# A change to a kernel

A Trainium2 kernel in raw Bass. Each change is traced through the code before it is run; then its result is given, and at the end why.

## The inputs

From the reference program:

~~~python
kernel_name = 'mk_conv_seq_d4_conv_nchw1024_r4_b827c9'
~~~

The reference program's inputs, by name, type and shape:

~~~text
x: float32 [1, 256, 32, 32]
L0_conv_mask: float32 [1, 4, 8, 8]
L0_conv_w1: float32 [64, 64, 1, 1]
L0_conv_w2: float32 [64, 16, 3, 3]
L0_conv_w3: float32 [256, 16, 1, 1]
L1_conv_w1: float32 [64, 256, 1, 1]
L1_conv_gn1_scale: float32 [64]
L1_conv_gn1_bias: float32 [64]
L1_conv_w_off: float32 [27, 64, 3, 3]
L1_conv_b_off: float32 [27]
L1_conv_w2: float32 [64, 64, 3, 3]
L1_conv_gn2_scale: float32 [64]
L1_conv_gn2_bias: float32 [64]
L1_conv_w3: float32 [256, 64, 1, 1]
L1_conv_gn3_scale: float32 [256]
L1_conv_gn3_bias: float32 [256]
L2_conv_w1: float32 [64, 256, 1, 1]
L2_conv_b1: float32 [64]
L2_conv_w_off: float32 [18, 64, 3, 3]
L2_conv_b_off: float32 [18]
L2_conv_w2: float32 [64, 64, 3, 3]
L2_conv_b2: float32 [64]
L2_conv_w3: float32 [256, 64, 1, 1]
L2_conv_b3: float32 [256]
L3_conv_theta_w: float32 [16, 256]
L3_conv_theta_b: float32 [16]
L3_conv_phi_w: float32 [16, 256]
L3_conv_phi_b: float32 [16]
L3_conv_g_w: float32 [16, 256]
L3_conv_g_b: float32 [16]
L3_conv_w_w: float32 [256, 16]
L3_conv_w_b: float32 [256]
L3_conv_bn_gamma: float32 [256]
L3_conv_bn_beta: float32 [256]
~~~

## The kernel

This version passes the check below. Parts that the changes do not touch are left out, as marked.

~~~python
from contextlib import ExitStack
import concourse.bass as bass
from concourse import mybir
F32 = mybir.dt.float32
F32R = mybir.dt.float32r
I32 = mybir.dt.int32
ALU = mybir.AluOpType
ACT = mybir.ActivationFunctionType
P = 128
C = 256
CT = C // P
H = W = 32
N = H * W
HALF = N // 2
TILES = N // P
ROWS = P // W
HID = 64
TAPS = 9
DENSE = 2
GTAPS = TAPS - DENSE
PAIRS = GTAPS // 2
CHUNKS = DENSE * TILES
PARTS = [(0, 4), (4, GTAPS)]
UNITS = len(PARTS) * TILES
IDLE = [13, 6, 14, 8, 12, 8, 10, 2, 6, 2, 4, 2, 3, 3, 1, 1]
LAG = 2
BESIDE = [0, 0, 1, 1, 2, 1, 1, 2, 1, 1, 2, 1, 1, 2, 0, 0]
RESIDUAL = [1, 0, 1, 2]
AHEAD = 2
FIRST_TAP_ENDS = [sum(BESIDE[:u + 1]) >= TILES for u in range(UNITS)].index(True)
PREPARE = [(-1, -1, -1), (3, FIRST_TAP_ENDS - AHEAD, 5)]
HRING = 3
SRING = 4
CORNERS = 4
PATCH = CORNERS * HID
PW = W + 2
GROUPS0 = 4
G0 = HID // GROUPS0
D = 16
EPS = 1e-5
MAGIC = 1.5 * 2.0 ** 23
SLOT = 32
RUN = N // P
RING = 5
TPAD = H
FIRST = [("w1c", CT * G0), ("w1m", CT * GROUPS0), ("mask", 64), ("w2c", TAPS * G0),
         ("w2m", GROUPS0), ("w3c", HID), ("w3m", GROUPS0), ("ident", P)]
SECOND = [("g2", P), ("g8", P), ("base", 3 * TILES * TAPS), ("dbase", 3 * CHUNKS), ("sel", 3 * DENSE), ("ramp", W + P),
          ("b1w1", CT * HID), ("b1off", TAPS * 27), ("b1boff", 27), ("b1w2", (PAIRS + 1) * HID), ("b1wd", DENSE * HID), ("b1w3", C),
          ("gn1s", 1), ("gn1b", 1), ("gn2s", 1), ("gn2b", 1), ("gn3s", CT), ("gn3b", CT),
          ("b2w1", CT * HID), ("b2off", TAPS * 18), ("b2boff", 18), ("b2w2", (PAIRS + 1) * HID), ("b2wd", DENSE * HID), ("b2w3", C),
          ("b2b1", 1), ("b2b2", 1), ("b2b3", CT),
          ("tpgw", CT * 4 * D), ("pgb", 2 * D), ("thb", 1), ("www", C),
          ("bns", CT), ("bnb", CT)]
B_C1 = 0
B_OM = 2
B_ST = [2, 3]
B_SMALL = 3
B_OFF = 4
B_V = 0
B_D = [4, 5]
B_Y = 6
B_C3 = 4
def width(fields):
    return sum(n for _, n in fields)
def conv_chain(nc, x_in, first_in, second_in, wb_in, out):
    with ExitStack() as ctx:
        def sb(name, shape, dt=F32):
            return ctx.enter_context(nc.sbuf_tensor(name, shape, dt))
        def sem(name):
            return ctx.enter_context(nc.semaphore(name))
# ... lines 72 to 79 left out
        for tile, fields in ((first, FIRST), (second, SECOND)):
            at = 0
            for name, n in fields:
                fld[name] = tile[:, at:at + n]
                at += n
        ident = fld["ident"]
        mask_x = sb("mask_x", [HID, 8, W])
        mask = sb("mask", [P, N])
        w1bd = sb("w1bd", [P, CT, GROUPS0, G0])
        w2s = sb("w2s", [P, TAPS, 2, HID], F32R)
        w3bd = sb("w3bd", [HID, GROUPS0, HID])
        feat = sb("feat", [HID, N + RUN])
        split = sb("split", [P, PW, PW], F32R)
        offw = [sb(f"offw{b}", [P, TAPS, 4, SLOT], F32R) for b in range(2)]
        om_sb = sb("om_sb", [2 * SLOT, N])
        om_split = sb("om_split", [P, N], F32R)
        m0 = sb("m0", [P, N])
        hid = 3 * [sb("hid", [HID, N])]
        feat_t = sb("feat_t", [P, RUN + 1, HID])
        bias_pos = [sb(f"bias_pos{b}", [P, 3, TILES, TAPS]) for b in range(2)]
        pos = sb("pos", [P, 3, TILES * TAPS])
        low = sb("low", [P, 2, TILES * TAPS])
        row_y = sb("row_y", [P, TILES * TAPS])
        dist = sb("dist", [P, 2, TILES * TAPS])
        absd = sb("absd", [P, 2, 2, TILES * TAPS])
        hat = sb("hat", [P, 2, 2, TILES * TAPS])
        sig = sb("sig", [P, TILES * TAPS])
        corner_w = sb("corner_w", [P, TILES * TAPS * CORNERS])
        hat_m = sb("hat_m", [P, 2, TILES * TAPS])
        idx = [sb(f"idx{b}", [P, TILES * TAPS], I32) for b in range(2)]
        G = sb("G", [P, RING, GTAPS, PATCH])
        GW = sb("GW", [P, CORNERS, GTAPS, HID])
        GA = sb("GA", [P, 2, GTAPS, HID])
        GS = sb("GS", [P, 2, GTAPS, HID])
# ... lines 114 to 116 left out
        V = sb("V", [P, TILES, DENSE, HID])
# ... lines 118 to 125 left out
        S_own = sb("S", [P, N])
        S = [S_own[:], x0[:, 0, :], x0[:, 1, :], mask[:]]
        sT = sb("sT", [P, 2, PAIRS + 1, P])
        st = sb("st", [P, CT, 2, 6])
        mv = sb("mv", [P, CT, 2])
        gm = sb("gm", [P, CT, 2])
        var = sb("var", [P, CT])
        rstd = sb("rstd", [P, CT])
        sc = sb("sc", [P, CT])
        nb = sb("nb", [P, CT])
        zeros = sb("zeros", [P, P])
        warm = sb("warm", [TPAD, 1])
        half_neg = sb("half_neg", [P, CT])
        pgT = feat[0:2 * D]
        pg = sb("pg", [P, TILES, 2 * D])
        th = sb("th", [2 * D, N])
        mt = sb("mt", [D, D])
        at_w = sb("at_w", [D + 1, C])
        ps = ctx.enter_context(nc.psum_tensor("ps", [P, 8, 512], F32))
        table = [nc.dram_tensor(f"table{b}", (TPAD + N, PATCH), F32, kind="Internal").ap()
                 for b in range(2)]
        s_first, s_second, s_wb = sem("s_first"), sem("s_second"), sem("s_wb")
        s_x = [sem(f"s_x{t}") for t in range(CT)]
        s_zero = sem("s_zero")
        s_const = sem("s_const")
        s_wbd = sem("s_wbd")
        s_masked = sem("s_masked")
        s_low = sem("s_low")
        s_d = sem("s_d")
# ... lines 155 to 172 left out
        s_sb = sem("s_sb")
        s_tr = sem("s_tr")
        s_om = sem("s_om")
        s_ftA, s_ftD = sem("s_ftA"), sem("s_ftD")
        s_tab = [sem(f"s_tab{b}") for b in range(2)]
        s_pos, s_idx, s_dist, s_abs = sem("s_pos"), sem("s_idx"), sem("s_dist"), sem("s_abs")
        s_hat, s_sig, s_w4 = sem("s_hat"), sem("s_sig"), sem("s_w4")
        s_gather = [[[sem(f"s_gather{b}_{t}_{part}") for part in range(len(PARTS))]
                     for t in range(TILES)] for b in range(2)]
        s_gw = sem("s_gw")
# ... lines 183 to 207 left out
        block = ctx.enter_context(nc.Block())
        def half(ap, h):
            return ap[:, h * HALF:(h + 1) * HALF]
        def half_rows(h):
            return slice(1 + h * H // 2, 1 + (h + 1) * H // 2)
        def as_rows(ap):
            return ap.rearrange("p (y x) -> p y x", x=W)
        def quarter(m, h):
            return ps[:, B_C3 + 2 * m + h, :]
        def chunks_at(u):
            return range(sum(BESIDE[:u]), sum(BESIDE[:u + 1]))
        def prepared_at(u, b):
            return [(i, axis) for i in range(DENSE) for axis in range(3 - b)
                    if PREPARE[i][axis] == u]
        QUARTERS = [(h, m) for h in range(2) for m in range(CT)]
        LAST_QUARTERS = [(0, 1), (0, 0), (1, 0), (1, 1)]
        order = [(b, i, axis, h) for b in range(2) for i in range(DENSE)
                 for axis in range(0, 3 - b, 2) for h in range(2)]
        def turn(*which):
            return order.index(which) % len(B_D), order.index(which) // len(B_D)
        def table_view(tab, row, side):
            return tab[row:row + N, side * P:(side + 1) * P].rearrange("(p j) e -> p j e", j=RUN)
        def table_source():
            ap = feat_t[:, 0:RUN, :]
            return bass.AP(ap.tensor, ap.offset, [list(ap.ap[0]), [HID, RUN], [1, 2 * HID]])
        @block.sync
        def _(sp):
            sp.dma_start(first[:], first_in).then_inc(s_first, 16)
            sp.dma_start(x0[:, 1, :], x_in[1]).then_inc(s_x[1], 16)
            sp.dma_start(second[:], second_in).then_inc(s_second, 16)
            sp.dma_start(at_w[D:D + 1, :], wb_in).then_inc(s_wb, 16)
            sp.wait_ge(s_zero, 1)
            for b in range(2):
                sp.dma_start(table[b][0:TPAD, 0:P], zeros[0:TPAD]).then_inc(s_tab[b], 16)
                sp.dma_start(table[b][N:N + TPAD, P:PATCH], zeros[0:TPAD]).then_inc(s_tab[b], 16)
            for b in range(2):
                sp.wait_ge(s_ftA, b + 1)
                sp.wait_ge(s_ftD, b + 1)
                sp.dma_start(table_view(table[b], TPAD, 0), table_source()).then_inc(s_tab[b], 16)
            for h, m in QUARTERS:
                sp.wait_ge(s_yo[m], h + 1)
                sp.dma_start(half(out[m], h), half(yo[:, m, :], h)).then_inc(s_out, 16)
            sp.wait_ge(s_out, 16 * len(QUARTERS))
        @block.gpsimd
        def _(pool):
            pool.memset(zeros[:], 0.0).then_inc(s_zero, 1)
            pool.memset(split[:].bitcast(F32), 0.0).then_inc(s_const, 1)
            for b in range(2):
                pool.memset(offw[b][:].bitcast(F32), 0.0).then_inc(s_const, 1)
            pool.memset(feat[:, N:], 0.0).then_inc(s_const, 1)
            pool.memset(half_neg[:], -0.5).then_inc(s_const, 1)
            pool.memset(th[:], 1.0).then_inc(s_const, 1)
            def power(norm, p, m):
                pool.wait_ge(s_var, norm)
                pool.tensor_tensor(rstd[0:p, 0:m], var[0:p, 0:m], half_neg[0:p, 0:m],
                                   ALU.pow).then_inc(s_pow, 1)
            def gathers(b):
                pool.wait_ge(s_tab[b], 64)
                for t in range(TILES):
                    done = b * TILES + t
                    if t % (TILES // 2) == 0:
                        pool.wait_ge(s_idx, 2 * b + t // (TILES // 2) + 1)
                    if done >= RING:
                        pool.wait_ge(s_gw, len(PARTS) * (done - RING + 1))
                    for k in range(GTAPS):
                        n = t * TAPS + k
                        pool.indirect_dma_start(
                            out=G[:, done % RING, k, :], out_offset=None, in_=table[b],
                            in_offset=bass.IndirectOffsetOnAxis(ap=idx[b][:, n:n + 1], axis=0),
                        ).then_inc(s_gather[b][t][int(k >= PARTS[1][0])], 16)
            power(1, HID, 1)
            gathers(0)
            power(2, HID, 1)
            power(3, P, CT)
            gathers(1)
            power(4, P, CT)
        @block.vector
        def _(dve):
            steps = [0]
            bias_steps = [0]
            def then(ins):
                steps[0] += 1
                ins.then_inc(s_d, 1)
                dve.wait_ge(s_d, steps[0])
            def channel_stats(norm, p, m):
                for i in range(m):
                    then(dve.bn_aggr(mv[0:p, i, :], st[0:p, i, :, :].rearrange("p a b -> p (a b)")))
                for i in range(m):
                    ins = dve.scalar_tensor_tensor(out=mv[0:p, i, 1:2], in0=mv[0:p, i, 0:1],
                                                   scalar=mv[0:p, i, 0:1], in1=mv[0:p, i, 1:2],
                                                   op0=ALU.mult, op1=ALU.add)
                    ins.then_inc(s_mv, 1) if i == m - 1 else then(ins)
            def scale_bias(norm, p, m, mean, gamma, beta):
                then(dve.tensor_scalar(nb[0:p, 0:m], mean, -1.0, None, ALU.mult))
                dve.wait_ge(s_pow, norm)
                then(dve.tensor_tensor(sc[0:p, 0:m], rstd[0:p, 0:m], gamma, ALU.mult))
                for i in range(m):
                    dve.scalar_tensor_tensor(out=nb[0:p, i:i + 1], in0=nb[0:p, i:i + 1],
                                             scalar=sc[0:p, i:i + 1], in1=beta[:, i:i + 1],
                                             op0=ALU.mult, op1=ALU.add).then_inc(s_sb, 1)
                bias_steps[0] += m
                dve.wait_ge(s_sb, bias_steps[0])
            def group_norm(norm, p, m, gamma, beta):
                dve.wait_ge(s_gm, norm)
                then(dve.tensor_copy(gm[0:p, 0:m, :],
                                     ps[0:p, B_OM, 0:2 * m].rearrange("p (m s) -> p m s", s=2)))
                for i in range(m):
                    then(dve.scalar_tensor_tensor(out=var[0:p, i:i + 1], in0=gm[0:p, i, 0:1],
                                                  scalar=gm[0:p, i, 0:1], in1=gm[0:p, i, 1:2],
                                                  op0=ALU.mult, op1=ALU.subtract))
                dve.tensor_scalar(var[0:p, 0:m], var[0:p, 0:m], -1.0, EPS, ALU.mult,
                                  ALU.add).then_inc(s_var, 1)
                scale_bias(norm, p, m, gm[0:p, 0:m, 0], gamma, beta)
# ... lines 321 to 357 left out
            dve.tensor_copy(sel[:].rearrange("p d a q -> p (d a) q"),
                            fld["sel"][:, :, None].to_broadcast([P, 3 * DENSE, P])).then_inc(s_sel, 1)
            dve.tensor_copy(ramp[:], fld["ramp"][0:1, :]).then_inc(s_sel, 1)
            dbase = fld["dbase"].rearrange("p (a d t) -> p a d t", a=3, d=DENSE)
            def offset_operands(b):
                bo = fld[f"b{b + 1}boff"].rearrange("p (a k) -> p a k", k=TAPS)
                dve.tensor_tensor(dbias[b][:, 0:3 - b], dbase[:, 0:3 - b],
                                  bo[:, 0:3 - b, GTAPS:, None].to_broadcast([P, 3 - b, DENSE, TILES]),
                                  ALU.add).then_inc(s_dbias, 1)
                n = (3 - b) * TAPS
                for a in range(3 - b):
                    dve.tensor_tensor(bias_pos[b][:, a], base[:, a],
                                      bo[:, a, None, :].to_broadcast([P, TILES, TAPS]),
                                      ALU.add).then_inc(s_bpos, 1)
                w = fld[f"b{b + 1}off"].rearrange("p (t o) -> p t o", o=n)
                then(dve.tensor_copy(offw[b][:, :, 0, 0:n], w))
                dve.tensor_tensor(offw[b][:, :, 1, 0:n], w, offw[b][:, :, 0, 0:n].bitcast(F32),
                                  ALU.subtract).then_inc(s_offw, 1)
            offset_operands(0)
            for h in range(2):
                dve.wait_ge(s_low, h + 1)
                then(dve.tensor_tensor(half(m0[0:HID], h), ps[0:HID, B_OM + h, :],
                                       half(m0[0:HID], h), ALU.add))
                dve.scalar_tensor_tensor(out=half(hid[0], h), in0=half(m0[0:HID], h), scalar=0.0,
                                         in1=half(mask[0:HID], h), op0=ALU.max,
                                         op1=ALU.mult).then_inc(s_hid[0], 1)
            for q, (h, m) in enumerate(QUARTERS):
                if m:
                    dve.wait_ge(s_c3[0], q + 1)
                    dve.tensor_scalar(half(x1[:, m, :], h), quarter(m, h), 0.0, None,
                                      ALU.max).then_inc(s_xd[0], 1)
            offset_operands(1)
            def split_image(b):
                for h in range(2):
                    rows = slice(1 + h * H // 2, 1 + (h + 1) * H // 2)
                    src = as_rows(half(feat, h))
                    dve.wait_ge(s_pad[b], h + 1)
                    hi = split[0:HID, rows, 1:1 + W]
                    dve.tensor_copy(hi, src).then_inc(s_hi[b], 1)
                    dve.wait_ge(s_hi[b], h + 1)
                    dve.tensor_tensor(split[HID:P, rows, 1:1 + W], src, hi.bitcast(F32),
                                      ALU.subtract).then_inc(s_lo[b], 1)
            def sampling(b):
                axes = 3 - b
                dve.wait_ge(s_tr, b + 1)
                dve.tensor_copy(feat_t[:, RUN, :], ps[:, B_C1 + 1, 0:HID]).then_inc(s_ftD, 1)
                if b:
                    dve.wait_ge(s_w4, 1)
                if not b:
                    dve.wait_ge(s_bpos, 5)
                for h in range(2):
                    om = (ps[:, B_OM + h, 0:TILES * SLOT]
                          .rearrange("p (t s o) -> p t s o", s=2, o=SLOT))
                    tiles = slice(h * TILES // 2, (h + 1) * TILES // 2)
                    n = slice(h * TILES // 2 * TAPS, (h + 1) * TILES // 2 * TAPS)
                    dve.wait_ge(s_om, 2 * b + h + 1)
                    out_pos = pos[:, 0:axes, n].rearrange("p a (t k) -> p t a k", k=TAPS)
                    for part, other in enumerate((bias_pos[b][:, 0:axes, tiles]
                                                  .rearrange("p a t k -> p t a k"), out_pos)):
                        dve.tensor_tensor(
                            out_pos,
                            om[:, :, part, 0:axes * TAPS].rearrange("p t (a k) -> p t a k", k=TAPS),
                            other, ALU.add).then_inc(s_pos, 1)
                        dve.wait_ge(s_pos, 4 * b + 2 * h + part + 1)
                    then(dve.tensor_scalar(low[:, :, n], pos[:, 0:2, n], -0.5, 0.0, ALU.add, ALU.max))
                    then(dve.tensor_scalar(low[:, :, n], low[:, :, n], MAGIC, MAGIC + W - 2,
                                           ALU.add, ALU.min))
                    then(dve.tensor_scalar(row_y[:, n], low[:, 1, n], MAGIC - TPAD // W, float(W),
                                           ALU.subtract, ALU.mult))
                    dve.scalar_tensor_tensor(out=idx[b][:, n], in0=low[:, 0, n], scalar=MAGIC,
                                             in1=row_y[:, n], op0=ALU.subtract,
                                             op1=ALU.add).then_inc(s_idx, 1)
                for h in range(2):
                    dve.wait_ge(s_omhi, 2 * b + h + 1)
                    dve.tensor_tensor(half(om_split[2 * SLOT:], h), half(om_sb, h),
                                      half(om_split[0:2 * SLOT], h).bitcast(F32),
                                      ALU.subtract).then_inc(s_omlo, 1)
                dve.scalar_tensor_tensor(out=dist[:], in0=low[:], scalar=MAGIC, in1=pos[:, 0:2],
                                         op0=ALU.subtract, op1=ALU.subtract).then_inc(s_dist, 1)
                dve.wait_ge(s_hat, b + 1)
                hy = hat[:, :, 1, :]
                if b == 0:
                    dve.wait_ge(s_sig, 1)
                    then(dve.tensor_tensor(hat_m[:], hat[:, :, 1, :],
                                           sig[:, None, :].to_broadcast([P, 2, TILES * TAPS]), ALU.mult))
                    hy = hat_m[:]
                w4 = corner_w[:].rearrange("p (n y x) -> p n y x", x=2, y=2)
                hx = hat[:, :, 0, :]
                dve.tensor_tensor(
                    w4, hx.rearrange("p r n -> p n r")[:, :, None, :].to_broadcast([P, TILES * TAPS, 2, 2]),
                    hy.rearrange("p r n -> p n r")[:, :, :, None].to_broadcast([P, TILES * TAPS, 2, 2]),
                    ALU.mult).then_inc(s_w4, 1)
                dve.wait_ge(s_w4, b + 1)
            def modulate(i):
                dve.wait_ge(s_hx, i + 1)
                for h in range(2):
                    n, count = turn(0, i, 2, h)
                    dve.wait_ge(s_free[n], count + 1)
                dve.tensor_tensor(hat_x[:, i], hat_x[:, i], mod_x[:], ALU.mult).then_inc(s_hxm, 1)
                dve.wait_ge(s_hxm, i + 1)
            def hidden_stats(h):
                dve.wait_ge(s_c2[1], h + 1)
                then(dve.bn_stats(st[0:HID, 0, h, :], ps[0:HID, B_C1 + h, :]))
            def weigh(b):
                for h in range(2):
# ... lines 463 to 465 left out
                def product(c):
                    cd = b * CHUNKS + c
                    if c % TILES == 0:
                        if b == 0:
                            modulate(c // TILES)
                        else:
                            dve.wait_ge(s_hx, DENSE + c // TILES + 1)
                    dve.wait_ge(s_hy, cd + 1)
                    if cd >= SRING:
                        dve.wait_ge(s_dense, cd - SRING + 1)
                    dve.tensor_tensor(S[cd % SRING], hat_y[cd % HRING], hat_x[:, c // TILES],
                                      ALU.mult).then_inc(s_S, 1)
                for u in range(UNITS):
                    if u == UNITS - 1 and not b:
                        hidden_stats(0)
                    chunks = list(chunks_at(u + 1))
                    t, part = divmod(u, len(PARTS))
                    k0, k1 = PARTS[part]
                    done = b * UNITS + u
                    w = corner_w[:, (t * TAPS + k0) * CORNERS:(t * TAPS + k1) * CORNERS]
                    dve.wait_ge(s_gather[b][t][part], 16 * (k1 - k0))
                    if done >= 2:
                        dve.wait_ge(s_gs, done - 1)
                    dve.tensor_tensor(
                        GW[:, :, k0:k1].rearrange("p c k e -> p k c e"),
                        G[:, (b * TILES + t) % RING, k0:k1].rearrange("p k (c e) -> p k c e", e=HID),
                        w.rearrange("p (k c) -> p k c", c=CORNERS)[:, :, :, None]
                        .to_broadcast([P, k1 - k0, CORNERS, HID]), ALU.mult).then_inc(s_gw, 1)
                    if chunks:
                        product(chunks.pop(0))
# ... lines 496 to 533 left out
            for h in range(2):
                dve.wait_ge(s_pgm, h + 1)
                tiles = slice(h * TILES // 2, (h + 1) * TILES // 2)
                dve.tensor_tensor(pg[:, tiles], ps[:, B_OM + h, 0:TILES * D]
                                  .rearrange("p (t e) -> p t e", e=2 * D),
                                  fld["pgb"][:, None, :].to_broadcast([P, TILES // 2, 2 * D]),
                                  ALU.add).then_inc(s_pg, 1)
            dve.wait_ge(s_mtm, 1)
            dve.tensor_scalar(mt[:], ps[0:D, B_SMALL, 0:D], 1.0 / N, None, ALU.mult).then_inc(s_mt, 1)
            dve.wait_ge(s_atm, 1)
            dve.tensor_copy(at_w[0:D, :], ps[0:D, B_SMALL, 0:C]).then_inc(s_at, 1)
            for q, (h, m) in enumerate(QUARTERS):
                dve.wait_ge(s_wy, q + 1)
                then(dve.bn_stats(st[:, m, h, :], quarter(m, h)))
            for m in range(CT):
                then(dve.bn_aggr(mv[:, m, :], st[:, m, :, :].rearrange("p a b -> p (a b)")))
            dve.tensor_scalar(var[:], mv[:, :, 1], EPS, None, ALU.add).then_inc(s_var, 1)
            scale_bias(4, P, CT, mv[:, :, 0], fld["bns"], fld["bnb"])
            for h in range(2):
                dve.scalar_tensor_tensor(out=half(yo[:, 1, :], h), in0=quarter(1, h),
                                         scalar=sc[:, 1:2], in1=half(x3[:, 1, :], h),
                                         op0=ALU.mult, op1=ALU.add).then_inc(s_finD, 1)
                dve.wait_ge(s_finA, h + 1)
                dve.tensor_tensor(half(yo[:, 0, :], h), half(yo[:, 0, :], h), half(x3[:, 0, :], h),
                                  ALU.add).then_inc(s_yo[0], 1)
        @block.scalar
        def _(act):
            act.dma_start(x0[:, 0, :], x_in[0]).then_inc(s_x[0], 16)
            act.wait_ge(s_zero, 1)
            act.activation(warm[:], zeros[0:TPAD, 0:1], ACT.Sigmoid)
            act.wait_ge(s_const, 1)
            for h in range(2):
                act.wait_ge(s_masked, h + 1)
                act.activation(split[0:HID, half_rows(h), 1:1 + W], as_rows(half(m0[0:HID], h)),
                               ACT.Copy).then_inc(s_hi[0], 1)
            for h in range(2):
                act.wait_ge(s_c2[0], h + 1)
                act.activation(half(m0[0:HID], h), ps[HID:P, B_OM + h, :], ACT.Copy).then_inc(s_low, 1)
            for q, (h, m) in enumerate(QUARTERS):
                if not m:
                    act.wait_ge(s_c3[0], q + 1)
                    act.activation(half(x1[:, m, :], h), quarter(m, h), ACT.Relu).then_inc(s_xa[0], 1)
            def features(b, scale, bias):
                for h in range(2):
                    act.wait_ge(s_c1[b], h + 1)
                    act.activation(half(feat, h), ps[0:HID, B_C1 + h, :], ACT.Relu,
                                   scale=scale, bias=bias).then_inc(s_pad[b], 1)
            def sampling(b):
                act.wait_ge(s_tr, b + 1)
                act.activation(feat_t[:, 0:RUN, :], ps[:, B_C1, :].rearrange("p (j e) -> p j e", e=HID),
                               ACT.Copy).then_inc(s_ftA, 1)
                act.wait_ge(s_ftA, b + 1)
                act.wait_ge(s_ftD, b + 1)
                act.dma_start(table_view(table[b], 0, 1), table_source()).then_inc(s_tab[b], 16)
                for h in range(2):
                    act.wait_ge(s_omc, 2 * b + h + 1)
                    act.activation(half(om_sb, h), ps[0:2 * SLOT, B_OFF + h, :],
                                   ACT.Copy).then_inc(s_omA, 1)
                for h in range(2):
                    act.wait_ge(s_omA, 2 * b + h + 1)
                    act.activation(half(om_split[0:2 * SLOT], h), half(om_sb, h),
                                   ACT.Copy).then_inc(s_omhi, 1)
                if b == 0:
                    act.wait_ge(s_pos, 4)
                    act.activation(sig[:], pos[:, 2], ACT.Sigmoid).then_inc(s_sig, 1)
                act.wait_ge(s_dist, b + 1)
                for r in range(2):
                    act.activation(absd[:, r], dist[:], ACT.Abs, bias=float(r)).then_inc(s_abs, 1)
                act.wait_ge(s_abs, 2 * b + 2)
                act.activation(hat[:], absd[:], ACT.Relu, scale=-1.0, bias=1.0).then_inc(s_hat, 1)
# ... lines 604 to 618 left out
            def prepare_modulation(b, i):
                if i:
                    act.wait_ge(s_hxm, i)
                for h in range(2):
                    n, count = turn(b, i, 2, h)
                    act.wait_ge(s_full[n], count + 1)
                    act.activation(half(mod_x, h), ps[:, B_D[n], :], ACT.Sigmoid,
                                   bias=dbias[b][:, 2, i, 0:1]).then_inc(s_free[n], 1)
            def prepare(b, u):
                for i, axis in prepared_at(u, b):
                    if axis == 0:
                        prepare_x(b, i)
                    if axis == 2:
                        prepare_modulation(b, i)
# ... lines 633 to 645 left out
            def hidden(h):
                act.wait_ge(s_c2[2], h + 1)
                act.activation(half(hid[2], h), ps[0:HID, B_C1 + h, :], ACT.Relu,
                               bias=fld["b2b2"][0:HID]).then_inc(s_hid[2], 1)
            def result(h):
                act.wait_ge(s_c3[2], LAST_QUARTERS.index((h, 0)) + 1)
                act.activation(half(x3[:, 0, :], h), quarter(0, h), ACT.Relu,
                               bias=fld["b2b3"][:, 0:1]).then_inc(s_xa[2], 1)
            def phi_g(h):
                act.wait_ge(s_tpg, h + 1)
                act.activation(half(pgT, h), ps[2 * D:4 * D, B_C1 + h, :], ACT.Copy).then_inc(s_pgT, 1)
            def samples(b):
                act.wait_ge(s_dbias, 2)
# ... lines 659 to 677 left out
            for q, (h, m) in enumerate(QUARTERS):
                act.wait_ge(s_t[1], q + 1)
                act.activation(half(x2[:, m, :], h), half(x2[:, m, :], h), ACT.Relu,
                               bias=nb[:, m:m + 1]).then_inc(s_xd[1] if m else s_xa[1], 1)
            features(2, 1.0, fld["b2b1"][0:HID])
            sampling(1)
# ... lines 684 to 689 left out
            for h in range(2):
                act.activation(half(th[0:D], h), ps[0:D, B_C1 + h, :], ACT.Identity,
                               bias=fld["thb"][0:D]).then_inc(s_th, 1)
            act.wait_ge(s_sb, 1 + 1 + CT + CT)
            for h in range(2):
# ... lines 695 to 697 left out
                act.activation(half(yo[:, 1, :], h), half(yo[:, 1, :], h), ACT.Identity,
                               bias=nb[:, 1:2]).then_inc(s_yo[1], 1)
        @block.tensor
        def _(pe):
            def keep_clock(bank, n, operand=ident):
                for _ in range(n):
                    pe.matmul(ps[:, bank, 0:P], operand, operand, start=True, stop=True)
            def conv1(b, weights, src, ready):
                m = weights.shape[2]
                for h in range(2):
                    for t in range(CT):
                        pe.wait_ge(ready[t], h + 1)
                        mm = pe.matmul(ps[0:m, B_C1 + h, :], weights[:, t, :], half(src[:, t, :], h),
                                       start=(t == 0), stop=(t == CT - 1))
                    mm.then_inc(s_c1[b], 1)
            def residual(src, quarters):
                for h, m in quarters:
                    pe.matmul(quarter(m, h), ident, half(src[:, m, :], h), start=True, stop=False)
            def conv3(b, weights, start):
                for h in range(2):
                    pe.wait_ge(s_hid[b], h + 1)
                    for m in range(CT):
                        pe.matmul(quarter(m, h), weights[:, m * P:(m + 1) * P], half(hid[b], h),
                                  start=start, stop=True).then_inc(s_c3[b], 1)
            def group_stats(norm, p, m, matrix):
                pe.wait_ge(s_mv, norm)
                pe.matmul(ps[0:p, B_OM, 0:2 * m], matrix[0:p, 0:p],
                          mv[0:p, 0:m, :].rearrange("p m s -> p (m s)"),
                          start=True, stop=True).then_inc(s_gm, 1)
            def features(b):
                pe.wait_ge(s_pad[b + 1], 2)
                for j in range(RUN + 1):
                    tr = pe.transpose(ps[:, B_C1 + j // RUN, (j % RUN) * HID:(j % RUN + 1) * HID],
                                      feat[:, j:j + (P - 1) * RUN + 1:RUN], ident[0:HID, 0:HID])
                tr.then_inc(s_tr, 1)
                keep_clock(7, IDLE[10 + b])
                pe.wait_ge(s_offw, b + 1)
                def to_pixels(h):
                    pe.wait_ge(s_omA, 2 * b + h + 1)
                    for t in range(TILES // 2):
                        om = pe.transpose(ps[:, B_OM + h, t * 2 * SLOT:(t + 1) * 2 * SLOT],
                                          half(om_sb, h)[:, t * P:(t + 1) * P],
                                          ident[0:2 * SLOT, 0:2 * SLOT])
                    om.then_inc(s_om, 1)
                for h in range(2):
                    for k in range(TAPS):
                        if h == 0 and k % 6 == 0:
                            pe.wait_ge(s_lo[b + 1], k // 6 + 1)
                        r = h * H // 2 + k // 3
                        om = pe.matmul(ps[:, B_OFF + h, :],
                                       offw[b][:, k].rearrange("p s o -> p (s o)"),
                                       split[:, r:r + H // 2, k % 3:k % 3 + W],
                                       start=(k == 0), stop=(k == TAPS - 1))
                        if h and k == 3:
                            to_pixels(0)
                    om.then_inc(s_omc, 1)
                to_pixels(1)
            def last_conv3(h, m):
                pe.wait_ge(s_hid[2], h + 1)
                pe.matmul(quarter(m, h), fld["b2w3"][0:HID, m * P:(m + 1) * P], half(hid[2], h),
                          start=False, stop=True).then_inc(s_c3[2], 1)
            def deform(b, weights, dense_weights):
                w = weights.rearrange("p (q o) -> p q o", o=HID)
                for h in range(2):
                    for t in range(4):
                        mm = pe.matmul(ps[:, B_V + h, t * P:(t + 1) * P],
                                       feat[:, (4 * h + t) * P:(4 * h + t + 1) * P],
                                       dense_weights[0:HID, :], start=True, stop=True)
                    mm.then_inc(s_V, 1)
                def positions(u):
                    for i, axis in prepared_at(u, b):
                        for h in range(2):
                            if axis == 1:
                                dst, full = ps[:, B_Y + h, :], s_y
                                if b + i:
                                    pe.wait_ge(s_ny, b * CHUNKS + i * TILES)
                            else:
                                n, count = turn(b, i, axis, h)
                                dst, full = ps[:, B_D[n], :], s_full[n]
                                if count:
                                    pe.wait_ge(s_free[n], count)
                            mm = pe.matmul(dst, sel[:, i, axis, :], half(om_split, h),
                                           start=True, stop=(axis == 2))
                            if axis < 2:
                                own = (ramp[:, None, 0:W] if axis == 0
                                       else ramp[:, h * H // 2:(h + 1) * H // 2, None])
                                mm = pe.matmul(dst, ramp[:, W:],
                                               own.to_broadcast([1, H // 2, W]),
                                               start=False, stop=True)
                            mm.then_inc(full, 1)
                def dense(c):
                    pe.wait_ge(s_S, b * CHUNKS + c + 1)
                    for h in range(2):
                        mm = pe.matmul(ps[0:HID, B_C1 + h, :], V[:, c % TILES, c // TILES, :],
                                       half(S[(b * CHUNKS + c) % SRING], h), start=(c == 0),
                                       stop=(c == CHUNKS - 1 and h == 0))
                        if c == CHUNKS - 1 and h == 0:
                            mm.then_inc(s_c2[b + 1], 1)
                    mm.then_inc(s_dense, 1)
                def pairs(u):
                    return range(u % 2 * 2, u % 2 * 2 + 2)
                def contract(u):
                    t = u // len(PARTS)
                    pe.wait_ge(s_sT, b * UNITS + u + 1)
                    for q in pairs(u):
                        mm = pe.matmul(ps[0:HID, B_C1 + t // 4, t % 4 * P:(t % 4 + 1) * P], w[:, q, :],
                                       sT[:, t % 2, q], start=False, stop=(u == UNITS - 1 and q == PAIRS))
                    if u == UNITS - 1:
                        mm.then_inc(s_c2[b + 1], 1)
# ... lines 807 to 810 left out
                def residual_at(u):
                    i = u - (UNITS - len(RESIDUAL))
                    return QUARTERS[sum(RESIDUAL[:i]):sum(RESIDUAL[:i + 1])] if i >= 0 else []
# ... lines 814 to 841 left out
            def theta_phi_g(h):
                first = [m for half_of, m in LAST_QUARTERS if half_of == h]
                for i in first:
                    pe.wait_ge(s_xd[2] if i else s_xa[2], h + 1)
                    mm = pe.matmul(ps[0:4 * D, B_C1 + h, :], tpgw[:, i, :], half(x3[:, i, :], h),
                                   start=(i == first[0]), stop=(i == first[-1]))
                mm.then_inc(s_tpg, 1)
            def phi_g_to_pixels(h):
                pe.wait_ge(s_pgT, h + 1)
                for t in range(TILES // 2):
                    tr = pe.transpose(ps[:, B_OM + h, t * 2 * D:(t + 1) * 2 * D],
                                      half(pgT, h)[:, t * P:(t + 1) * P], ident[0:2 * D, 0:2 * D])
                tr.then_inc(s_pgm, 1)
            pe.wait_ge(s_zero, 1)
            keep_clock(7, IDLE[0], zeros[:])
            pe.wait_ge(s_first, 16)
# ... lines 858 to 939 left out
        for axis in range(3):
# ... lines 941 to 946 left out
def pack(fields, parts):
    import numpy as np
    packed = np.zeros((P, width(fields)), np.float32)
    at = 0
    for name, n in fields:
        a = parts[name]
        a = a.reshape(a.shape[0], -1)
        packed[:a.shape[0], at:at + a.shape[1]] = a
        at += n
    return packed
def lay_out(i):
    import numpy as np
    def col(v):
        return v.reshape(-1, P).T
    def twice(v):
        return np.concatenate([v, v]).reshape(P, 1)
    def taps(w):
        return np.tile(w.reshape(w.shape[0], HID, TAPS).transpose(1, 2, 0), (2, 1, 1))
    def channels(w):
        return w.reshape(w.shape[0], CT, P).transpose(2, 1, 0)
    def dense(w):
        return w.reshape(HID, HID, TAPS)[:, :, GTAPS:].transpose(1, 2, 0)
    def pairs(w):
        w = w.reshape(HID, HID, TAPS).transpose(2, 1, 0)[:GTAPS]
        w = np.concatenate([w[:-1], np.zeros_like(w[:1]), w[-1:]], 0)
        return w.reshape(PAIRS + 1, P, HID).transpose(1, 0, 2)
    def rows(v):
        return np.broadcast_to(v.reshape(1, -1), (P, v.size))
    xy = [2 * k + 1 for k in range(TAPS)] + [2 * k for k in range(TAPS)]
# ... lines 976 to 981 left out
    parts.update({
        "w1c": w1, "mask": np.tile(np.repeat(m, G0, 0), (2, 1)), "w2c": w2, "w3c": w3,
# ... lines 984 to 1002 left out
def kernel(**inputs):
# ... lines 1004 to 1009 left out
    args = [nc.dram_tensor(k, a.shape, mybir.dt.from_np(a.dtype), kind="ExternalInput").ap()
            for k, a in arrays.items()]
    out = nc.dram_tensor("out", (CT, P, N), F32, kind="ExternalOutput").ap()
# ... lines 1013 to 1016 left out
~~~

## The check

Each version is built for the chip and then run in the instruction-level simulator with its race detector on. The run must end, and the outputs must be finite and agree with the reference within bounds. A version can fail by a data race, a semaphore race, a deadlock, NaN or inf, wrong values, a read of memory that it has not written, or a refusal by the build. The simulator fills memory that was never written with NaN and refuses most reads of bytes that still belong to an earlier tile.

## Change 1, to the kernel above

~~~diff
--- before.py
+++ after.py
@@ -42,7 +42,6 @@
 SLOT = 32
 RUN = N // P
 RING = 5
-TPAD = H
 FIRST = [("w1c", CT * G0), ("w1m", CT * GROUPS0), ("mask", 64), ("w2c", TAPS * G0),
          ("w2m", GROUPS0), ("w3c", HID), ("w3m", GROUPS0), ("ident", P)]
 SECOND = [("g2", P), ("g8", P), ("base", 3 * TILES * TAPS), ("dbase", 3 * CHUNKS), ("sel", 3 * DENSE), ("ramp", W + P),
@@ -88,14 +87,14 @@
         w1bd = sb("w1bd", [P, CT, GROUPS0, G0])
         w2s = sb("w2s", [P, TAPS, 2, HID], F32R)
         w3bd = sb("w3bd", [HID, GROUPS0, HID])
-        feat = sb("feat", [HID, N + RUN])
+        feat = sb("feat", [HID, N + W])
         split = sb("split", [P, PW, PW], F32R)
         offw = [sb(f"offw{b}", [P, TAPS, 4, SLOT], F32R) for b in range(2)]
         om_sb = sb("om_sb", [2 * SLOT, N])
         om_split = sb("om_split", [P, N], F32R)
         m0 = sb("m0", [P, N])
         hid = 3 * [sb("hid", [HID, N])]
-        feat_t = sb("feat_t", [P, RUN + 1, HID])
+        feat_t = sb("feat_t", [P, RUN, 2, HID])
         bias_pos = [sb(f"bias_pos{b}", [P, 3, TILES, TAPS]) for b in range(2)]
         pos = sb("pos", [P, 3, TILES * TAPS])
         low = sb("low", [P, 2, TILES * TAPS])
@@ -134,7 +133,7 @@
         sc = sb("sc", [P, CT])
         nb = sb("nb", [P, CT])
         zeros = sb("zeros", [P, P])
-        warm = sb("warm", [TPAD, 1])
+        warm = sb("warm", [H, 1])
         half_neg = sb("half_neg", [P, CT])
         pgT = feat[0:2 * D]
         pg = sb("pg", [P, TILES, 2 * D])
@@ -142,7 +141,7 @@
         mt = sb("mt", [D, D])
         at_w = sb("at_w", [D + 1, C])
         ps = ctx.enter_context(nc.psum_tensor("ps", [P, 8, 512], F32))
-        table = [nc.dram_tensor(f"table{b}", (TPAD + N, PATCH), F32, kind="Internal").ap()
+        table = [nc.dram_tensor(f"table{b}", (N // 2, 2, P), F32, kind="Internal").ap()
                  for b in range(2)]
         s_first, s_second, s_wb = sem("s_first"), sem("s_second"), sem("s_wb")
         s_x = [sem(f"s_x{t}") for t in range(CT)]
@@ -225,25 +224,23 @@
                  for axis in range(0, 3 - b, 2) for h in range(2)]
         def turn(*which):
             return order.index(which) % len(B_D), order.index(which) // len(B_D)
-        def table_view(tab, row, side):
-            return tab[row:row + N, side * P:(side + 1) * P].rearrange("(p j) e -> p j e", j=RUN)
-        def table_source():
-            ap = feat_t[:, 0:RUN, :]
-            return bass.AP(ap.tensor, ap.offset, [list(ap.ap[0]), [HID, RUN], [1, 2 * HID]])
+        def table_rows(tab, part):
+            rows = tab.rearrange("r s e -> (r s) e").rearrange("(p j) e -> p j e", j=RUN)
+            return rows[:, part * RUN // 2:(part + 1) * RUN // 2, :]
+        def table_source(part):
+            return (feat_t[:, part * RUN // 2:(part + 1) * RUN // 2]
+                    .rearrange("p j s e -> p j (s e)"))
         @block.sync
         def _(sp):
             sp.dma_start(first[:], first_in).then_inc(s_first, 16)
             sp.dma_start(x0[:, 1, :], x_in[1]).then_inc(s_x[1], 16)
             sp.dma_start(second[:], second_in).then_inc(s_second, 16)
             sp.dma_start(at_w[D:D + 1, :], wb_in).then_inc(s_wb, 16)
-            sp.wait_ge(s_zero, 1)
-            for b in range(2):
-                sp.dma_start(table[b][0:TPAD, 0:P], zeros[0:TPAD]).then_inc(s_tab[b], 16)
-                sp.dma_start(table[b][N:N + TPAD, P:PATCH], zeros[0:TPAD]).then_inc(s_tab[b], 16)
             for b in range(2):
                 sp.wait_ge(s_ftA, b + 1)
+                sp.dma_start(table_rows(table[b], 0), table_source(0)).then_inc(s_tab[b], 16)
                 sp.wait_ge(s_ftD, b + 1)
-                sp.dma_start(table_view(table[b], TPAD, 0), table_source()).then_inc(s_tab[b], 16)
+                sp.dma_start(table_rows(table[b], 1), table_source(1)).then_inc(s_tab[b], 16)
             for h, m in QUARTERS:
                 sp.wait_ge(s_yo[m], h + 1)
                 sp.dma_start(half(out[m], h), half(yo[:, m, :], h)).then_inc(s_out, 16)
@@ -262,7 +259,7 @@
                 pool.tensor_tensor(rstd[0:p, 0:m], var[0:p, 0:m], half_neg[0:p, 0:m],
                                    ALU.pow).then_inc(s_pow, 1)
             def gathers(b):
-                pool.wait_ge(s_tab[b], 64)
+                pool.wait_ge(s_tab[b], 32)
                 for t in range(TILES):
                     done = b * TILES + t
                     if t % (TILES // 2) == 0:
@@ -273,7 +270,7 @@
                         n = t * TAPS + k
                         pool.indirect_dma_start(
                             out=G[:, done % RING, k, :], out_offset=None, in_=table[b],
-                            in_offset=bass.IndirectOffsetOnAxis(ap=idx[b][:, n:n + 1], axis=0),
+                            in_offset=bass.IndirectOffsetOnAxis(ap=idx[b][:, n:n + 1], axis=1),
                         ).then_inc(s_gather[b][t][int(k >= PARTS[1][0])], 16)
             power(1, HID, 1)
             gathers(0)
@@ -399,8 +396,9 @@
                                       ALU.subtract).then_inc(s_lo[b], 1)
             def sampling(b):
                 axes = 3 - b
-                dve.wait_ge(s_tr, b + 1)
-                dve.tensor_copy(feat_t[:, RUN, :], ps[:, B_C1 + 1, 0:HID]).then_inc(s_ftD, 1)
+                dve.wait_ge(s_tr, 2 * b + 2)
+                dve.tensor_copy(feat_t[:, RUN // 2:].rearrange("p j s e -> p (j s e)"),
+                                ps[:, B_C1 + 1, :]).then_inc(s_ftD, 1)
                 if b:
                     dve.wait_ge(s_w4, 1)
                 if not b:
@@ -422,7 +420,7 @@
                     then(dve.tensor_scalar(low[:, :, n], pos[:, 0:2, n], -0.5, 0.0, ALU.add, ALU.max))
                     then(dve.tensor_scalar(low[:, :, n], low[:, :, n], MAGIC, MAGIC + W - 2,
                                            ALU.add, ALU.min))
-                    then(dve.tensor_scalar(row_y[:, n], low[:, 1, n], MAGIC - TPAD // W, float(W),
+                    then(dve.tensor_scalar(row_y[:, n], low[:, 1, n], MAGIC, float(W),
                                            ALU.subtract, ALU.mult))
                     dve.scalar_tensor_tensor(out=idx[b][:, n], in0=low[:, 0, n], scalar=MAGIC,
                                              in1=row_y[:, n], op0=ALU.subtract,
@@ -441,11 +439,11 @@
                     then(dve.tensor_tensor(hat_m[:], hat[:, :, 1, :],
                                            sig[:, None, :].to_broadcast([P, 2, TILES * TAPS]), ALU.mult))
                     hy = hat_m[:]
-                w4 = corner_w[:].rearrange("p (n y x) -> p n y x", x=2, y=2)
+                w4 = corner_w[:].rearrange("p (n x y) -> p n x y", x=2, y=2)
                 hx = hat[:, :, 0, :]
                 dve.tensor_tensor(
-                    w4, hx.rearrange("p r n -> p n r")[:, :, None, :].to_broadcast([P, TILES * TAPS, 2, 2]),
-                    hy.rearrange("p r n -> p n r")[:, :, :, None].to_broadcast([P, TILES * TAPS, 2, 2]),
+                    w4, hx.rearrange("p r n -> p n r")[:, :, :, None].to_broadcast([P, TILES * TAPS, 2, 2]),
+                    hy.rearrange("p r n -> p n r")[:, :, None, :].to_broadcast([P, TILES * TAPS, 2, 2]),
                     ALU.mult).then_inc(s_w4, 1)
                 dve.wait_ge(s_w4, b + 1)
             def modulate(i):
@@ -560,7 +558,7 @@
         def _(act):
             act.dma_start(x0[:, 0, :], x_in[0]).then_inc(s_x[0], 16)
             act.wait_ge(s_zero, 1)
-            act.activation(warm[:], zeros[0:TPAD, 0:1], ACT.Sigmoid)
+            act.activation(warm[:], zeros[0:H, 0:1], ACT.Sigmoid)
             act.wait_ge(s_const, 1)
             for h in range(2):
                 act.wait_ge(s_masked, h + 1)
@@ -579,12 +577,9 @@
                     act.activation(half(feat, h), ps[0:HID, B_C1 + h, :], ACT.Relu,
                                    scale=scale, bias=bias).then_inc(s_pad[b], 1)
             def sampling(b):
-                act.wait_ge(s_tr, b + 1)
-                act.activation(feat_t[:, 0:RUN, :], ps[:, B_C1, :].rearrange("p (j e) -> p j e", e=HID),
+                act.wait_ge(s_tr, 2 * b + 1)
+                act.activation(feat_t[:, 0:RUN // 2].rearrange("p j s e -> p (j s e)"), ps[:, B_C1, :],
                                ACT.Copy).then_inc(s_ftA, 1)
-                act.wait_ge(s_ftA, b + 1)
-                act.wait_ge(s_ftD, b + 1)
-                act.dma_start(table_view(table[b], 0, 1), table_source()).then_inc(s_tab[b], 16)
                 for h in range(2):
                     act.wait_ge(s_omc, 2 * b + h + 1)
                     act.activation(half(om_sb, h), ps[0:2 * SLOT, B_OFF + h, :],
@@ -726,10 +721,15 @@
                           start=True, stop=True).then_inc(s_gm, 1)
             def features(b):
                 pe.wait_ge(s_pad[b + 1], 2)
-                for j in range(RUN + 1):
-                    tr = pe.transpose(ps[:, B_C1 + j // RUN, (j % RUN) * HID:(j % RUN + 1) * HID],
-                                      feat[:, j:j + (P - 1) * RUN + 1:RUN], ident[0:HID, 0:HID])
-                tr.then_inc(s_tr, 1)
+                for j in range(RUN):
+                    for side in range(2):
+                        at = (2 * j + side) % RUN * HID
+                        first_col = j + side * W
+                        tr = pe.transpose(ps[:, B_C1 + j // (RUN // 2), at:at + HID],
+                                          feat[:, first_col:first_col + (P - 1) * RUN + 1:RUN],
+                                          ident[0:HID, 0:HID])
+                    if j % (RUN // 2) == RUN // 2 - 1:
+                        tr.then_inc(s_tr, 1)
                 keep_clock(7, IDLE[10 + b])
                 pe.wait_ge(s_offw, b + 1)
                 def to_pixels(h):
~~~

### Trace

1. Hunks in order.
- Constants: `TPAD` goes.
- SBUF: `feat` becomes `[HID, N + W]` (1056 columns, was 1032). `feat_t` becomes `[P, RUN, 2, HID]` (1024 floats, was 576). `warm` stays 32 rows.
- DRAM: `table` becomes `(512, 2, 128)`.
- `table_view` and `table_source` are replaced by `table_rows` and `table_source(part)`.
- SP: the four zero DMAs and the `s_zero` wait go; two DMAs per block remain, one after `s_ftA`, one after `s_ftD`.
- Pool: the `s_tab` wait is 32, and the gather index is on axis 1.
- DVE: waits `s_tr` 2b+2 and copies a whole bank. `row_y` loses its shift. `w4` order becomes x, y.
- ACT: waits `s_tr` 2b+1, copies bank 0; two waits and one DMA go.
- PE: 16 transposes into banks 0 and 1, with two increments of `s_tr`.

2. Do the transposes stay inside `feat` and cover the banks? For j=0, side=0: columns 0..1016 in steps of 8, bank 0, offset 0. For j=0, side=1: first column 32, offset 64. For j=3, side=1: offset 7*64 = 448, so bank 0 is full at 512. For j=4, side=0: `(8) % 8` = 0, bank 1. For j=7, side=1: first column 39, last 39+1016 = 1055, slice end 1056. This equals N + W, so every access is in bounds. Each output is 64 fp32 columns inside one bank.

3. Are the 32 columns past N written? `pool.memset(feat[:, N:], 0.0)` covers 1024..1055. The former code read column 1024 of the same memset (j=8), so this memset was already a producer. The printed order reaches further: the memset precedes `power(1, ...)` on Pool, whose `s_pow` gates `scale_bias` on DVE, which increments `s_sb`; the sampled features need that scale and bias. ACT's wait for it is in lines left out. No data column is NaN by the printed lines. `pgT = feat[0:2 * D]` is used only through `half`, up to 1024.

4. Do the `s_tr` counts fit? PE increments at j=3 and j=7. Block 0 gives 1, 2; block 1 gives 3, 4. ACT waits 1, then 3; DVE waits 2, then 4. The single producer is PE, where the Trainium skill's TensorE page says matmuls start and complete in program order, so value 1 means all eight transposes of bank 0. ACT reads bank 0 while PE writes bank 1: different banks, hence no collision under the PSUM page.

5. Contents. Partition p, index j, side s holds pixel 8p+j+32s. The ACT copy puts 512 columns into `feat_t[:, 0:4]`, and DVE puts 512 into `feat_t[:, 4:8]`. Both rearranged operands are [128, 512]. `table_rows` takes row 8p+j and 128 elements, parts 0:4 and 4:8; source and destination are both [128, 4, 128]. So table row n holds features of n and n+32.

6. Gather. `axis=1` of (512, 2, 128) has 128 elements after that axis, so an index n addresses element 128n. Each partition takes 256 elements: rows n and n+1, that is (x0,y0), (x0,y1), (x1,y0), (x1,y1). The largest index: `low` is capped at MAGIC+30, so 30 + 30*32 = 990; 990*128+256 = 126976, below 131072. The reading depends on the axis giving a stride rather than a limit of 2; no printed line contradicts that, and the Trainium skill does not say.

7. Do the weights match that order? `w4` is now `(n x y)`. `hx[..., :, None]` varies over x and `hy[..., None, :]` over y, so flat corner c = 2x+y. `weigh` multiplies corner c of `G` with corner c of `corner_w`. The sums after it are partly left out; they add the corners for each tap, so a consistent permutation changes only rounding.

8. `row_y`: (low_y - MAGIC)*32. Formerly MAGIC-1 added 32 to skip the pad rows; those rows no longer exist. The index therefore fits row n.

9. `s_tab`. Per block the increments were 2 zero DMAs, 1 from SP, 1 from ACT: 64. Now there are 2 from SP: 32. Value 32 requires both to finish fully, so the DMA page's warning about shared counts does not bite. SP's waits `s_ftA` and `s_ftD` precede the DMA reading each half. The two write disjoint DRAM rows, and together fill all 1024, so no zero rows are required.

10. Rewriting `feat_t` in block 1: block 0's DMAs completed before Pool's gathers could start, and the gathers feed `weigh(0)` and everything leading to `features(2, ...)`. The write is ordered after the read.

11. Waits that went with the removed ACT block: `s_ftA` and `s_ftD` at b+1. Formerly ACT's `om_sb` copies came after `s_ftD`, so PE's `wait_ge(s_omA, ...)` also told it that DVE had left bank 1. Does anything else protect bank 1? `deform` starts with `ps[:, B_V + h, ...]`, banks 0 and 1, with no printed wait. ACT's reading of bank 0 is still ahead of `s_omA`, since its queue is strict FIFO. DVE's copy of bank 1 needs another edge, such as one on DVE's later `s_omlo`, which follows `s_ftD` on DVE. `positions` reads `om_split` with no printed wait on `s_omlo`, so some wait for it stands in left-out lines, either ahead of `deform` or after its V matmuls. The main PE sequence between `features` and `deform` is left out. The question stays open, but no printed line shows the race.

12. The timing of step 11: DVE's copy is ready when `s_tr` arrives, ahead of 18 offset matmuls of 512 columns and both `to_pixels`. DVE cannot pass `s_om` without having issued it. Timing alone is not an order; it only makes an actual overlap improbable.

13. Remaining places. `zeros[0:H, 0:1]` still has 32 rows for `warm`, and ACT still waits `s_zero`. SP no longer touches `zeros`, so it needs no such wait. SBUF grows by 1792 + 96 = 1888 bytes per partition; the full total cannot be formed because allocations are left out. DVE and ACT reading fp32 PSUM and writing fp32 SBUF are legal.

14. Weighing: layout, index, corner order, counts and bounds agree throughout. The riskiest places are the axis-1 gather, closed by `(N // 2, 2, P)` giving stride 128 and a top address inside the table, and the lost `s_ftD` edge ahead of the V matmuls, which depends on unseen waits. With no printed line that fails, a pass is forecast, with a data race on bank 1 as the leading alternative.

Verdict before the run: it passes the check (chance of passing: 72 in 100).

### Result

The version failed with a data race.

~~~text
PsumBankConflict: PSUM bank conflict (core 0): PE WRITE(ps) and the earlier DVE READ(ps) both use PSUM bank 1, partitions 0-31, and nothing orders them: the earlier instruction is DVE instruction #47 and engine PE is only synchronized with DVE instructions through #46.
Prior Instruction I-530 : DVE TensorCopy wait:S[s_tr]>=2 out=[dt.float32@feat_t_set+512:[[1024, 128], [1, 512]]] in=[dt.float32@ps_set+512:[[4096, 128], [1, 512]]]  update:S[s_ftD]++1
Current Instruction I-1577 :  PE Matmult out=[dt.float32@ps_set+512:[[4096, 128], [1, 128]]] in=[dt.float32@second_set+1340:[[3105, 64], [1, 128]], dt.float32@feat_set+512:[[1056, 64], [1, 128]]] start_tensor_calc=True stop_tensor_calc=True tile_size=(64, 128) tile_position=(0, 0) 
~~~

## Trying a fix

Step 11 found it: I-530 is DVE's `s_ftD` copy of bank 1, #47, and I-1577 is the V matmul in `deform` at h=1 (`ps+512`). PE knows DVE only through #46. A repair needs PE to wait for `s_ftD` before that half, in both blocks.

~~~diff
--- before.py
+++ after.py
@@ -760,4 +760,6 @@
                 w = weights.rearrange("p (q o) -> p q o", o=HID)
                 for h in range(2):
+                    if h:
+                        pe.wait_ge(s_ftD, b + 1)
                     for t in range(4):
                         mm = pe.matmul(ps[:, B_V + h, t * P:(t + 1) * P],
~~~

Count b+1 is raised by exactly the bank 1 copy of block b, so the V matmuls of h=1 follow that read. The copy needs only `s_tr` at 2b+2, which PE raises in `features`, so no circular wait appears if `deform` follows it. Bank 0 stays covered by ACT's order through `s_omA`. The remaining risk is the axis 1 gather or a second fault hidden behind this stop, which weighs less than the evidence for a pass. Chance of passing: 86 in 100.

The patched version passed the check.

The pass confirms the missing edge; the patched version was not run on a chip. The patch cures the fault in both blocks and gives up only a start of the h=1 V matmuls before DVE's copy ends. The forecast's "needs only `s_tr`" is too narrow: DVE's earlier instructions and their waits come first. That `deform` follows `features` was an assumption about left-out lines. Bank 0 still rests on ACT's order before `s_omA`. A PE wait on `s_ftD` is not the only possible repair, as "A repair needs PE to wait" suggests: ACT's wait on `s_ftD` ahead of its `om_sb` copies gave the same edge before the change.

## Why change 1 failed

By the Trainium skill's PSUM page, a TensorE write and a VectorE read of one bank and quadrant at once raise `PSUM_COLLISION`. Before the change, ACT's `act.wait_ge(s_ftD, b + 1)` stood ahead of its `om_sb` copies, so `s_omA` passed DVE's order on to PE in `to_pixels`. A chip is exposed as well, although the 18 offset matmuls in between make an overlap unlikely (not run).

The trace in hindsight. Step 11 reached the right place and then left it open: "no printed line shows the race". It was wrong to let possible unseen waits decide. The printed PE waits in `features` are `s_pad`, `s_offw`, `s_lo` and `s_omA`. None of them carries the DVE copy once ACT stops waiting for `s_ftD`, and the head of `deform` has no wait at all.

The argument from `s_omlo` did not help. A wait for `om_split` is needed only where `positions` reads it, and in `deform` the V matmuls are printed ahead of that definition.

Step 12 rightly said that timing is not an order, but its remark on improbability still softened the verdict; the checker asks for an edge. Step 14 then ranked the race as the alternative, where a removed edge with no printed replacement should have led. The patched version passed with that one edge put back, so the axis-1 gather, which step 14 also ranked among the riskiest places, was no fault.

To carry over. When a wait is removed from one engine, with or without a DMA, list what later increments on that engine told the others. Check that any memory those others reuse still has an edge from each earlier access that conflicts. For PSUM, that includes any access by another engine to the same bank and quadrant, whether a read or a write.
